# A change to a kernel

A Trainium2 kernel in raw Bass. Each change is traced through the code before it is run; then its result is given, and at the end why.

## The inputs

From the reference program:

~~~python
kernel_name = 'mk_decoder_preln_d1_seqx_r2_da12f2'
~~~

The reference program's inputs, by name, type and shape:

~~~text
x: float32 [8, 224, 512]
ctx_768: float32 [8, 750, 384]
L0_attn_w_qkv: float32 [2048, 512]
L0_attn_w_gated: float32 [1024, 512]
L0_attn_w_proj: float32 [512, 1024]
L0_attn_decay: float32 [8]
L0_xattn_Wq: float32 [512, 512]
L0_xattn_Wk: float32 [384, 512]
L0_xattn_Wv: float32 [384, 512]
L0_xattn_Wo: float32 [512, 512]
L0_xattn_bo: float32 [512]
L0_ffn_w1: float32 [2048, 512]
L0_ffn_b1: float32 [2048]
L0_ffn_w2: float32 [512, 2048]
L0_ffn_b2: float32 [512]
L0_ffn_gamma: float32 [512]
L0_ffn_beta: float32 [512]
~~~

## The kernel

This version passes the check below. Parts that the changes do not touch are left out, as marked.

~~~python
from contextlib import ExitStack
import numpy as np
import concourse.bass as bass
from concourse import mybir
F32 = mybir.dt.float32
F32R = mybir.dt.float32r
BF16 = mybir.dt.bfloat16
ALU = mybir.AluOpType
ACT = mybir.ActivationFunctionType
AX = mybir.AxisListType
NB, T, D = 8, 224, 512
TT = 112
H = 8
DK, DV = 64, 128
SC, DC = 750, 384
ST = 125
NST = SC // ST
KC = D // 128
CC = DC // 128
# ... lines 20 to 37 left out
def build(nc, x, ctx_t, wa, wp, wb, w1, w2, decay, bo, b1, b2, gamma, beta, ident, xpos, bits, out):
    g_scr = nc.dram_tensor("g_scr", (NB, 128, H, T), F32, kind="Internal").ap()
    pw_scr = nc.dram_tensor("pw_scr", (H, T + TT), F32, kind="Internal").ap()
    x1_scr = nc.dram_tensor("x1_scr", (NB, T, D), F32, kind="Internal").ap()
    x2_scr = nc.dram_tensor("x2_scr", (NB, T, D), F32, kind="Internal").ap()
    x2_flat = x2_scr.rearrange("b t d -> (b t) d").rearrange("(n p) d -> n p d", p=128)
    out_flat = out.rearrange("b t d -> (b t) d").rearrange("(n p) d -> n p d", p=128)
    stack = ExitStack()
    with stack:
        def alloc(into, name, shape, dt):
            return into.enter_context(nc.sbuf_tensor(name, shape, dt))
# ... lines 49 to 60 left out
        xb = alloc(pa, "xb", [TT, 2, D], F32)
# ... lines 62 to 77 left out
        gn_ve = small[:, 160:176].rearrange("p (g t h) -> p g t h", g=2, t=2)
        gn_rs = small[:, 176:192].rearrange("p (g t h) -> p g t h", g=2, t=2)
        gn_nm = small[:, 192:208].rearrange("p (g t h) -> p g t h", g=2, t=2)
        w_scan = alloc(pa, "w_scan", [128, 1024], F32)
        qk_raw = alloc(pa, "qk_raw", [128, 2, 2 * T], F32)
        qk_sin = alloc(pa, "qk_sin", [128, 2, 2 * T], F32)
        qk_cos = alloc(pa, "qk_cos", [128, 2, 2 * T], F32)
        land = ExitStack()
        wa_raw = alloc(land, "wa_raw", [128, 2, KC, 512], F32)
        land.close()
        gate = alloc(pa, "gate", [128, H, T], F32)
        s_f = alloc(pa, "s_f", [TT, 2, T + TT], F32)
        s_hi = alloc(pa, "s_hi", [TT, 2, T + TT], F32R)
        s_lo = alloc(pa, "s_lo", [TT, 2, T + TT], F32R)
        alloc(pa, "land_rest", [128, 2 * KC * 512 - H * T - 3 * 2 * (T + TT)], F32)
        g_f = alloc(pa, "g_f", [128, H, T], F32)
        pa.close()
        nrm_rows = nrm[:, :, :, :].rearrange("p t h n -> p (t h n)")
        pw_bit = nrm_rows[0:1, 0:NBIT * H].rearrange("p (b h) -> p b h", b=NBIT)
        pw_dec = nrm_rows[0:1, 64:64 + NBIT * H].rearrange("p (b h) -> p b h", b=NBIT)
        pw_exp = nrm_rows[0:1, 128:128 + NBIT * H].rearrange("p (b h) -> p b h", b=NBIT)
        pw_zero = nrm_rows[0:1, 1024:1024 + H * TT].rearrange("p (h n) -> p h n", h=H)
        pw_row = g_f[0:1, :, :]
        pw_rev = dmat[0:1, :, :]
        d_rev = nrm_rows[:, 0:H * T].rearrange("p (h t) -> p h t", h=H)
        pw = ExitStack()
        wb_hi = alloc(pw, "wb_hi", [128, 14, 512], F32R)
        wb_lo = alloc(pw, "wb_lo", [128, 14, 512], F32R)
        w1_q = alloc(pw, "w1_q", [128, KC, HID], BF16)
        w2_q = alloc(pw, "w2_q", [128, HC, D], BF16)
        wq_inv = alloc(pw, "wq_inv", [128, 2], F32)
        w_mean = alloc(pw, "w_mean", [128, 2], F32)
        pa2 = ExitStack()
        w_raw = alloc(pa2, "w_raw", [128, 2, 2048], F32)
        wp_hi = alloc(pa2, "wp_hi", [128, H, 512], F32R)
        wp_lo = alloc(pa2, "wp_lo", [128, H, 512], F32R)
        g_in = alloc(pa2, "g_in", [128, 2, H, T], F32)
        g_hi = alloc(pa2, "g_hi", [128, 2, H, T], F32R)
        g_lo = alloc(pa2, "g_lo", [128, 2, H, T], F32R)
        xr = alloc(pa2, "xr", [TT, 2, D], F32)
        xo = alloc(pa2, "xo", [TT, 2, D], F32)
        w_t1 = alloc(pa2, "w_t1", [128, 2048], F32)
# ... lines 120 to 125 stand in the diff
        xn2 = alloc(pb, "xn2", [TT, 2, D], F32)
        yt_hi = alloc(pb, "yt_hi", [128, KC, T], F32R)
        yt_lo = alloc(pb, "yt_lo", [128, KC, T], F32R)
        q_hi = alloc(pb, "q_hi", [128, KC, T], F32R)
        q_lo = alloc(pb, "q_lo", [128, KC, T], F32R)
        k_hi = alloc(pb, "k_hi", [128, KC, SC], F32R)
        k_lo = alloc(pb, "k_lo", [128, KC, SC], F32R)
        v_cat = alloc(pb, "v_cat", [ST, NST, 4, 4, DK], F32R)
        ctx_raw = alloc(pb, "ctx_raw", [128, CC, SC], F32)
        o_f = alloc(pb, "o_f", [128, KC, T], F32)
# ... lines 136 to 142 stand in the diff
        bl_rs = small2[:, 18:20]
        negmax = small2[:, 32:48].rearrange("p (t h) -> p t h", t=2)
        rsum = small2[:, 48:64].rearrange("p (t h) -> p t h", t=2)
        rinv = small2[:, 64:80].rearrange("p (t h) -> p t h", t=2)
        pc = ExitStack()
        c_hi = alloc(pc, "c_hi", [128, CC, SC], F32R)
        c_lo = alloc(pc, "c_lo", [128, CC, SC], F32R)
        pc.close()
        prob = alloc(pb, "prob", [TT, 2, 2, SC], F32)
        pt_hi = alloc(pb, "pt_hi", [ST, 3, 2 * T], F32R)
# ... lines 153 to 163 stand in the diff
        xq_t = alloc(ph, "xq_t", [128, 2, KC, 128], BF16)
        h_f = alloc(ph, "h_f", [128, 2, HID], F32)
        h_g = alloc(ph, "h_g", [128, 2, HID], F32)
        hq = alloc(ph, "hq", [128, 2, HID], BF16)
        hq_t = alloc(ph, "hq_t", [128, 2, HC, 128], BF16)
        cout = alloc(ph, "cout", [128, 2, D], F32)
# ... lines 170 to 175 stand in the diff
        const_in = sem("const_in")
        wa_in = [sem("wa_in0"), sem("wa_in1")]
        wa_split_hi = sem("wa_split_hi")
        wa_split_lo = sem("wa_split_lo")
        d_pow = sem("d_pow")
        d_step = sem("d_step")
        d_scr = sem("d_scr")
        d_in = sem("d_in")
        d_mat = sem("d_mat")
        held_dve = sem("held_dve")
        held_pool = sem("held_pool")
        init = sem("init")
        x_in = sem("x_in")
        ln_stats = sem("ln_stats")
        ln_var = sem("ln_var")
        ln_eps = sem("ln_eps")
        ln_rstd = sem("ln_rstd")
        xn_done = sem("xn_done")
        xt_full = sem("xt_full")
        xt_hi_done = sem("xt_hi_done")
        xt_lo_done = sem("xt_lo_done")
        qk_full = sem("qk_full")
        qk_raw_done = sem("qk_raw_done")
        qk_shuf = sem("qk_shuf")
        qk_sin_done = sem("qk_sin_done")
        qk_cos_done = sem("qk_cos_done")
        qk_rot = sem("qk_rot")
        qk_hi_done = sem("qk_hi_done")
        qk_lo_done = sem("qk_lo_done")
        v_full = sem("v_full")
        v_hi_done = sem("v_hi_done")
        v_lo_done = sem("v_lo_done")
        s_full = sem("s_full")
        s_mul = sem("s_mul")
        s_hi_done = sem("s_hi_done")
        s_lo_done = sem("s_lo_done")
        pv_done = sem("pv_done")
        gn_stats = sem("gn_stats")
        gn_var = sem("gn_var")
        gn_eps = sem("gn_eps")
        gn_rstd = sem("gn_rstd")
# ... lines 217 to 232 left out
        wf_q = sem("wf_q")
# ... lines 234 to 240 left out
        x1_out = sem("x1_out")
        bo_in = sem("bo_in")
        b_x_in = sem("b_x_in")
# ... lines 244 to 255 left out
        c_in = sem("c_in")
        c_hi_done = sem("c_hi_done")
        c_lo_done = sem("c_lo_done")
# ... lines 259 to 281 left out
        x2_done = sem("x2_done")
        x2_out = sem("x2_out")
        f_const = sem("f_const")
        f_bias = sem("f_bias")
        f_init = sem("f_init")
        f_in = [sem("f_in0"), sem("f_in1")]
        f_vec = sem("f_vec")
        f_var = sem("f_var")
        f_eps = sem("f_eps")
        f_rstd = sem("f_rstd")
# ... lines 292 to 406 left out
        def a_act():
            act = nc.scalar
            def w_hi_part(n):
                act.wait_ge(wa_in[n % 2], 16 * (n // 2 + 1))
                act.activation(wa_hi[:, :, n, :], wa_raw[:, n % 2, :, :], ACT.Copy).then_inc(wa_split_hi, 1)
# ... lines 412 to 428 left out
                for t in range(2):
                    for h in range(4):
                        bank, cols = head_bank(t, 4 * g + h)
                        m = act.activation(nrm[:, t, 4 * g + h, :], P[:TT, bank, cols], ACT.Identity,
                                           bias=gn_nm[:, g, t, h:h + 1], scale=gn_rs[:, g, t, h:h + 1])
                m.then_inc(nrm_done, 1)
            def w_abs(b, k):
                act.wait_ge(scan_in, 32 * b + 16 * k + 16)
                act.activation(w_scan[:, :], w_scan[:, :], ACT.Abs, accum_out=w_part[:, k:k + 1]).then_inc(scan_abs, 1)
            def body(b, more):
                for u in range(4):
                    if u == 3:
                        w_abs(b, 0)
                    act.wait_ge(v_full, 4 * b + u + 1)
                    act.activation(v_hi[:, u // 2, (u % 2) * 512:(u % 2 + 1) * 512], P[:TT, RING[u], :], ACT.Copy).then_inc(v_hi_done, 1)
                for u in range(4):
                    if u == 3:
                        w_abs(b, 1)
                    act.wait_ge(gate_full, 4 * b + u + 1)
                    act.activation(gate[:, 2 * u:2 * u + 2, :].rearrange("p c t -> p (c t)"), P[:, RING[u], 0:2 * T], ACT.Silu).then_inc(gate_done, 1)
                for h in range(H):
                    act.wait_ge(s_mul, 8 * b + h + 1)
                    if h >= 2:
                        act.wait_ge(pv_done, 8 * b + h - 1)
                    act.activation(s_hi[:, h % 2, :], s_f[:, h % 2, :], ACT.Copy).then_inc(s_hi_done, 1)
                if more:
                    x_hi(b + 1)
                    qk_copy(b + 1, 0)
                normalise(b, 0)
                if more:
                    qk_copy(b + 1, 1)
                    qk_split(b + 1, 0)
                    qk_copy(b + 1, 2)
                normalise(b, 1)
                if more:
                    qk_copy(b + 1, 3)
                    qk_split(b + 1, 1)
                    qk_split(b + 1, 2)
                    qk_split(b + 1, 3)
            act.sem_inc(nrm_done, A_LN0)
            w_hi_part(0)
# ... lines 470 to 485 stand in the diff
            body(NB - 1, False)
        def a_dve():
            dve = nc.vector
            dve.sem_inc(g_done, G0)
            def ln_stats_part(b):
                dve.wait_ge(x_in, 16 * b + 16)
                for t in range(2):
                    dve.bn_stats(ln_st[:, t, :], xb[:, t, :]).then_inc(ln_stats, 1)
                for t in range(2):
                    dve.wait_ge(ln_stats, 2 * b + t + 1)
                    dve.sem_inc(held_dve, 1)
                    dve.bn_aggr(ln_mv[:, t, :], ln_st[:, t, :]).then_inc(ln_var, 1)
            def ln_scale_part(b):
                dve.wait_ge(ln_rstd, b + 1)
                for t in range(2):
                    dve.tensor_scalar(xb[:, t, :], xb[:, t, :], ln_mv[:, t, 0:1], ln_rs[:, t:t + 1], ALU.subtract, ALU.mult).then_inc(xn_done, 1)
            def w_lo_part(n):
                dve.wait_ge(wa_split_hi, n + 1)
                dve.tensor_tensor(wa_lo[:, :, n, :], wa_raw[:, n % 2, :, :], raw(wa_hi[:, :, n, :]), ALU.subtract).then_inc(wa_split_lo, 1)
            def x_lo(b):
                for t in range(2):
                    dve.wait_ge(xt_hi_done, 2 * b + t + 1)
                    tile = slice(t * TT, (t + 1) * TT)
                    dve.tensor_tensor(xt_lo[:, :, tile], P[:, 4 + t, 0:KC * TT].rearrange("p (c t) -> p c t", c=KC),
                                      raw(xt_hi[:, :, tile]), ALU.subtract).then_inc(xt_lo_done, 1)
            def rot_step(b, u):
                if u >= 2:
                    w = u - 2
                    dve.wait_ge(qk_hi_done, 4 * b + w + 1)
                    out_ = qk_lo[:, w // 2, 2 * (w % 2):2 * (w % 2) + 2, :].rearrange("p c t -> p (c t)")
                    hi_ = qk_hi[:, w // 2, 2 * (w % 2):2 * (w % 2) + 2, :].rearrange("p c t -> p (c t)")
                    dve.tensor_tensor(out_, qk_sin[:, w % 2, :], raw(hi_), ALU.subtract).then_inc(qk_lo_done, 1)
                if u < 4:
                    dve.wait_ge(qk_raw_done, 4 * b + u + 1)
                    if u >= 2:
                        dve.wait_ge(qk_lo_done, 4 * b + u - 1)
                    dve.sem_inc(held_dve, 1)
                    dve.stream_shuffle(qk_sin[:, u % 2, :], qk_raw[:, u % 2, :], SWAP).then_inc(qk_shuf, 1)
                    dve.wait_ge(qk_shuf, 4 * b + u + 1)
                    table = tab[:, 2 * (u // 2) + 1, 2 * (u % 2):2 * (u % 2) + 2, :].rearrange("p c t -> p (c t)")
                    dve.tensor_tensor(qk_sin[:, u % 2, :], qk_sin[:, u % 2, :], table, ALU.mult).then_inc(qk_sin_done, 1)
                if 1 <= u < 5:
                    w = u - 1
                    dve.wait_ge(qk_sin_done, 4 * b + w + 1)
                    dve.wait_ge(qk_cos_done, 4 * b + w + 1)
                    dve.tensor_tensor(qk_sin[:, w % 2, :], qk_sin[:, w % 2, :], qk_cos[:, w % 2, :], ALU.add).then_inc(qk_rot, 1)
# ... lines 532 to 545 left out
            def body(b, more):
# ... lines 547 to 549 left out
                    dve.tensor_tensor(v_lo[:, u // 2, half], P[:TT, RING[u], :], raw(v_hi[:, u // 2, half]), ALU.subtract).then_inc(v_lo_done, 1)
                if more:
                    ln_stats_part(b + 1)
                    ln_scale_part(b + 1)
                for h in range(H + 1):
                    if h < H:
                        dve.wait_ge(s_full, 8 * b + h + 1)
                        if h >= 2:
                            dve.wait_ge(s_lo_done, 8 * b + h - 1)
                        dve.tensor_tensor(s_f[:, h % 2, 0:T], P[:TT, RING[h % 4], 0:T], dmat[:, h, :], ALU.mult)
                        dve.tensor_tensor(s_f[:, h % 2, T:T + TT], P[:TT, RING[h % 4], T:T + TT], dmat[:, h, 0:TT], ALU.mult).then_inc(s_mul, 1)
                    if h >= 1:
                        w = h - 1
                        dve.wait_ge(s_hi_done, 8 * b + w + 1)
                        dve.tensor_tensor(s_lo[:, w % 2, :], s_f[:, w % 2, :], raw(s_hi[:, w % 2, :]), ALU.subtract).then_inc(s_lo_done, 1)
                head_stats(b, 0, 0)
                if more:
                    x_lo(b + 1)
                head_stats(b, 0, 1)
                head_mean(b, 0)
                head_stats(b, 1, 0)
                head_stats(b, 1, 1)
                head_mean(b, 1)
                head_shift(b, 0)
                if more:
                    rot_step(b + 1, 0)
                head_shift(b, 1)
                if more:
                    rot_step(b + 1, 1)
                    rot_step(b + 1, 2)
                dve.wait_ge(g_out, 16 * b + 16)
                for u in range(4):
                    dve.wait_ge(t_full, 4 * b + u + 1)
                    dve.wait_ge(gate_done, 4 * b + u + 1)
                    dve.tensor_tensor(g_f[:, 2 * u:2 * u + 2, :].rearrange("p c t -> p (c t)"), P[:, RING[u], 0:2 * T],
                                      gate[:, 2 * u:2 * u + 2, :].rearrange("p c t -> p (c t)"), ALU.mult).then_inc(g_done, 1)
                if more:
                    for u in range(3, 6):
                        rot_step(b + 1, u)
            ln_stats_part(0)
            ln_scale_part(0)
            w_lo_part(0)
# ... lines 592 to 603 stand in the diff
                have = 2 ** k
                more = min(have, T - have)
                dve.wait_ge(d_step, k + 1)
                dve.tensor_tensor(pw_row[:, :, have:have + more], pw_row[:, :, 0:more],
# ... lines 608 to 615 stand in the diff
            with dve.Fori(0, NB - 1) as b:
                body(b, True)
            body(NB - 1, False)
        def a_pe():
            pe = nc.tensor
            def x_transposes(b):
                for t in range(2):
                    pe.wait_ge(xn_done, 2 * b + t + 1)
                    if not isinstance(b, int):
                        pe.wait_ge(s_mul, 8 * b - 1 + t)
                    for c in range(KC):
                        m = pe.transpose(P[:, 4 + t, c * TT:(c + 1) * TT], xb[:, t, c * 128:(c + 1) * 128], idn[:TT, :TT])
                    m.then_inc(xt_full, 1)
            def qk_products(b):
                pe.wait_ge(xt_lo_done, 2 * b + 2)
                for u in range(4):
                    if isinstance(b, int):
                        pe.wait_ge(wa_split_lo, u // 2 + 1)
                    for j in range(2):
                        n = 4 * (u // 2) + 2 * (u % 2) + j
                        for c in range(KC):
                            cols = slice((n % 4) * 128, (n % 4 + 1) * 128)
                            m = mm3(pe, P[:, RING[u], j * T:(j + 1) * T], wa_hi[:, c, n // 4, cols], wa_lo[:, c, n // 4, cols],
                                    xt_hi[:, c, :], xt_lo[:, c, :], c == 0, c == KC - 1)
                    m.then_inc(qk_full, 1)
            def body(b, more):
                for u in range(4):
                    pe.wait_ge(qk_raw_done, 4 * b + u + 1)
                    pe.wait_ge(g_done, G0 + 4 * b - 3 + u)
                    pe.wait_ge(wa_split_lo, 3 + u % 2)
                    t, n = u // 2, 2 + u % 2
                    tile = slice(t * TT, (t + 1) * TT)
                    for c in range(KC):
                        m = mm3(pe, P[:TT, RING[u], :], xt_hi[:, c, tile], xt_lo[:, c, tile], wa_hi[:, c, n, :], wa_lo[:, c, n, :],
                                c == 0, c == KC - 1)
                    m.then_inc(v_full, 1)
                for u in range(4):
                    pe.wait_ge(v_lo_done, 4 * b + u + 1)
                    pe.wait_ge(wa_split_lo, 5 + u // 2)
                    for j in range(2):
                        n = 2 * u + j
                        cols = slice((n % 4) * 128, (n % 4 + 1) * 128)
# ... lines 658 to 700 left out
                            m = pe.transpose(P[:, RING[u], j * T + t * TT:j * T + (t + 1) * TT], nrm[:, t, 2 * u + j, :], idn[:TT, :TT])
                    m.then_inc(t_full, 1)
            pe.wait_ge(ident_in, 16)
            x_transposes(0)
            qk_products(0)
            with pe.Fori(0, NB - 1) as b:
                body(b, True)
            body(NB - 1, False)
        WP_LOADS, WB_LOADS = 2, 4
        W_CUTS = [(0, 4), (4, 7), (7, 10), (10, 14)]
        F_PIECES = [(k, c) for k in range(2) for c in range(4)]
        W_USES = WP_LOADS + WB_LOADS + len(F_PIECES)
        def w_source(n):
            if n < WP_LOADS:
                return wp[n * 512:(n + 1) * 512, :].rearrange("(c p) n -> p c n", p=128), 4, 512
            if n < WP_LOADS + WB_LOADS:
                a, b = W_CUTS[n - WP_LOADS]
                return wb[a * 128:b * 128, :].rearrange("(c p) n -> p c n", p=128), b - a, 512
            k, c = F_PIECES[n - WP_LOADS - WB_LOADS]
            if k == 0:
                return w1[c * 128:(c + 1) * 128, :].rearrange("(c p) n -> p c n", p=128), 1, HID
            return w2[c * 512:(c + 1) * 512, :].rearrange("(c p) n -> p c n", p=128), 4, 512
        def w_place(n):
            _, chunks, width = w_source(n)
            return w_raw[:, n % 2, 0:chunks * width].rearrange("p (c n) -> p c n", c=chunks)
        def w_target(hi, n):
            if n < WP_LOADS:
                return (wp_hi if hi else wp_lo)[:, 4 * n:4 * n + 4, :]
            a, b = W_CUTS[n - WP_LOADS]
            return (wb_hi if hi else wb_lo)[:, a:b, :]
        N_SPLIT = WP_LOADS + WB_LOADS
        W_SPLIT_AT = ((2, 3), (4, 5), (), (), (), (), (), ())
        F_QUANT_AT = ((), (), (0,), (1,), (2,), (3, 4), (5, 6), (7,))
        X10 = 4
        def a2_sync():
            sp = nc.sync
            sp.wait_ge(t_full, 4 * NB)
            sp.wait_ge(g_out, 16 * NB + 16)
            sp.dma_start(xr[:, :, :], x[0].rearrange("(t p) d -> p t d", p=TT)).then_inc(xr_in, 16)
            def pair(j, last):
                for k in range(2):
# ... lines 742 to 747 stand in the diff
                        sp.dma_start(xr[:, :, :], x[2 * j + k + 1].rearrange("(t p) d -> p t d", p=TT)).then_inc(xr_in, 16)
# ... lines 749 to 754 stand in the diff
            pool.wait_ge(g_out, 16 * NB + 16)
            pool.memset(ones[:, :], 1.0).then_inc(ones_done, 1)
            for n in range(WP_LOADS, W_USES):
                pool.wait_ge(w_used[n % 2], n // 2)
                pool.dma_start(w_place(n), w_source(n)[0]).then_inc(w_in[n % 2], 16)
        def w_arrived(eng, n):
            if n < WP_LOADS:
                eng.wait_ge(wp_in[n], 16)
            else:
                eng.wait_ge(w_in[n % 2], 16 * (n // 2))
        def a2_act():
            act = nc.scalar
            def w_hi_part(n):
                w_arrived(act, n)
                act.activation(w_target(True, n), w_place(n), ACT.Copy).then_inc(w_hi_done, 1)
            act.wait_ge(pv_done, 8 * NB)
            for n in range(WP_LOADS):
                w_hi_part(n)
            act.wait_ge(t_full, 4 * NB)
            for b in range(NB):
                act.wait_ge(g_back[b % 2], 16 * (b // 2 + 1))
                if b >= 2:
                    act.wait_ge(y_full, 2 * b - 2)
                act.activation(g_hi[:, b % 2, :, :], g_in[:, b % 2, :, :], ACT.Copy).then_inc(gs_hi, 1)
                for n in W_SPLIT_AT[b]:
                    w_hi_part(n)
        def a2_dve():
            dve = nc.vector
            dve.sem_inc(x1_done, X10)
            def w_lo_part(n):
                dve.wait_ge(w_hi_done, n + 1)
                dve.tensor_tensor(w_target(False, n), w_place(n), raw(w_target(True, n)), ALU.subtract).then_inc(w_used[n % 2], 1)
            def f_quant(m):
                n = N_SPLIT + m
                k, c = F_PIECES[m]
                w_arrived(dve, n)
                if m >= 1:
                    dve.wait_ge(wf_q, 3 * m)
                dve.tensor_scalar(w_t1[:, :], w_raw[:, n % 2, :], wq_inv[:, k:k + 1], -1.0, ALU.mult, ALU.max).then_inc(wf_q, 1)
                dve.wait_ge(wf_q, 3 * m + 1)
                dve.sem_inc(w_used[n % 2], 1)
                dve.tensor_scalar(w_t1[:, :], w_t1[:, :], 1.0, MAGIC, ALU.min, ALU.add).then_inc(wf_q, 1)
                dve.wait_ge(wf_q, 3 * m + 2)
                dst = w1_q[:, c, :] if k == 0 else w2_q[:, 4 * c:4 * c + 4, :].rearrange("p c n -> p (c n)")
                dve.tensor_scalar(dst, w_t1[:, :], MAGIC, None, ALU.subtract).then_inc(wf_q, 1)
            def f_scale():
                dve.wait_ge(wf_tot, 1)
                dve.tensor_scalar(w_mean[:, :], P[:, 4, 0:2], 1.0 / (D * HID), EPS, ALU.mult, ALU.max).then_inc(wf_scale, 1)
# ... lines 803 to 805 left out
            for n in range(WP_LOADS):
                w_lo_part(n)
            for b in range(NB):
# ... lines 809 to 812 left out
                for n in W_SPLIT_AT[b]:
                    w_lo_part(n)
                if b == 0:
                    f_scale()
                for m in F_QUANT_AT[b]:
                    f_quant(m)
            residual_a2(NB - 1)
        def residual_a2(b):
            dve = nc.vector
            dve.wait_ge(xr_in, 16 * b + 16)
            if b >= 1:
                dve.wait_ge(x1_out, 16 * b)
            for t in range(2):
                dve.wait_ge(y_full, 2 * b + t + 1)
                dve.tensor_tensor(xo[:, t, :], P[:TT, 2 * (b % 2) + t, :], xr[:, t, :], ALU.add).then_inc(x1_done, 1)
        def a2_pe():
            pe = nc.tensor
            pe.wait_ge(scan_sum, 2 * NB + 1)
            pe.wait_ge(ones_done, 1)
            pe.wait_ge(g_done, G0 + 4 * NB)
            pe.matmul(P[:, 4, 0:2], ones[:, :], w_acc[:, :], start=True, stop=True).then_inc(wf_tot, 1)
            pe.wait_ge(w_used[0], 1)
            pe.wait_ge(w_used[1], 1)
            def pair(j):
                for k in range(2):
                    pe.wait_ge(gs_lo, 2 * j + k + 1)
                    for t in range(2):
                        pe.wait_ge(x1_done, 4 * j + 2 * k + t + 1)
                        tile = slice(t * TT, (t + 1) * TT)
                        for c in range(H):
                            m = mm3(pe, P[:TT, 2 * k + t, :], g_hi[:, k, c, tile], g_lo[:, k, c, tile], wp_hi[:, c, :], wp_lo[:, c, :],
                                    c == 0, c == H - 1)
                        m.then_inc(y_full, 1)
            with pe.Fori(0, NB // 2 - 1) as j:
                pair(j)
            pair(NB // 2 - 1)
        X20 = 2
        NT = 3 * H
        K_WIDE = (376, 374)
        K_HALF = (slice(0, 376), slice(376, SC))
        KV_BANK = (6, 7, 4, 5)
        on_hi, on_lo = k_hi[:, :, 0:T], k_lo[:, :, 0:T]
        def score_row(t):
            return P[:TT, 2 * t:2 * t + 2, :].rearrange("p b n -> p (b n)")[:, 0:SC]
# ... lines 857 to 873 stand in the diff
            sp.wait_ge(x2_done, X20 + 2 * b + 2)
            sp.dma_start(x2_scr[b].rearrange("(t p) d -> p t d", p=TT), xs[:, :, :]).then_inc(x2_out, 16)
        def b_pool():
            pool = nc.gpsimd
            pool.sem_inc(x2_out, 16)
            def ln(b):
                pool.wait_ge(b_var, 2 * b + 2)
                pool.sem_inc(held_pool, 1)
                pool.tensor_scalar(bl_ve, bl_mv[:, :, 1], EPS, None, ALU.add).then_inc(b_eps, 1)
                pool.wait_ge(b_eps, b + 1)
                pool.tensor_tensor(bl_rs, bl_ve, mhalf[:TT, 0:2], ALU.pow).then_inc(b_rstd, 1)
            def residual(b):
                pool.wait_ge(x2_out, 16 * b + 16)
                for t in range(2):
                    pool.wait_ge(b_xn, 2 * b + t + 1)
                    pool.tensor_tensor(xs[:, t, :], xc[:, t, :], bo_b[:, :], ALU.add).then_inc(b_xbias, 1)
            ln(0)
            with pool.Fori(0, NB - 1) as b:
                residual(b)
                ln(b + 1)
            residual(NB - 1)
        def b_act():
            act = nc.scalar
            def x_hi(b):
                for t in range(2):
                    act.wait_ge(b_xt_full, 2 * b + t + 1)
                    act.activation(yt_hi[:, :, t * TT:(t + 1) * TT],
                                   P[:, 2 + t, 0:KC * TT].rearrange("p (c t) -> p c t", c=KC), ACT.Copy).then_inc(b_xt_hi, 1)
            def q_hi_part(b):
                for u in range(2):
                    act.wait_ge(b_q_full, 2 * b + u + 1)
                    act.activation(q_hi[:, 2 * u:2 * u + 2, :].rearrange("p c t -> p (c t)"), P[:, 4 + u, 0:2 * T], ACT.Copy,
                                   scale=QK_SCALE).then_inc(b_q_hi, 1)
            def c_hi_part(b, c):
                act.activation(c_hi[:, c, :], ctx_raw[:, c, :], ACT.Copy).then_inc(c_hi_done, 1)
            def body(b, prefetch):
                for u in range(8):
                    act.wait_ge(k_full, 8 * b + u + 1)
                    act.activation(k_hi[:, u // 2, K_HALF[u % 2]], P[:, KV_BANK[u % 4], 0:K_WIDE[u % 2]], ACT.Copy).then_inc(k_hi_done, 1)
                for s in range(NST):
                    act.wait_ge(bv_full, NST * b + s + 1)
                    act.activation(v_cat[:, s, :, 0:4:3, :], P[:ST, KV_BANK[s % 4], :].rearrange("p (c j d) -> p c j d", c=4, j=2),
# ... lines 916 to 927 left out
                def o_half(h):
                    act.wait_ge(o_full, NT * b + 3 * h + 3)
                    here, there = slice((h % 2) * DK, (h % 2 + 1) * DK), slice((1 - h % 2) * DK, (2 - h % 2) * DK)
                    act.activation(o_tmp[here, :], P[there, 7, (h % 2) * T:(h % 2 + 1) * T], ACT.Copy).then_inc(o_tmp_done, 1)
# ... lines 932 to 948 left out
                if prefetch:
                    x_hi(b + 1)
                    act.wait_ge(c_in, 16 * b + 32)
# ... lines 952 to 961 left out
            act.wait_ge(c_in, 16)
# ... lines 963 to 968 left out
        def b_dve():
            dve = nc.vector
            def ln_stats_part(b):
                dve.wait_ge(b_x_in, 16 * b + 16)
                for t in range(2):
                    dve.bn_stats(bl_st[:, t, :], xc[:, t, :]).then_inc(b_stats, 1)
# ... lines 975 to 978 left out
            def ln_scale_part(b):
                dve.wait_ge(b_rstd, b + 1)
                for t in range(2):
                    dve.tensor_scalar(xn2[:, t, :], xc[:, t, :], bl_mv[:, t, 0:1], bl_rs[:, t:t + 1], ALU.subtract, ALU.mult).then_inc(b_xn, 1)
# ... lines 983 to 993 left out
            def c_lo_part(b, c):
                dve.wait_ge(c_hi_done, CC * b + c + 1)
                dve.tensor_tensor(c_lo[:, c, :], ctx_raw[:, c, :], raw(c_hi[:, c, :]), ALU.subtract).then_inc(c_lo_done, 1)
            def body(b, prefetch):
# ... lines 998 to 1033 left out
                dve.tensor_copy(r_x[:, :, :, :].rearrange("p t h d -> p (t h) d"),
                                small2[:, 64:80].rearrange("p (n d) -> p n d", d=1).broadcast_to([TT, 2 * H, DK])).then_inc(r_exp, 1)
# ... lines 1036 to 1056 left out
            dve.wait_ge(bo_in, 16)
# ... lines 1058 to 1066 left out
        def b_pe():
# ... lines 1068 to 1084 left out
            def body(b, prefetch):
                for u in range(8):
# ... lines 1087 to 1091 left out
                    for c in range(CC):
                        if u == 0:
                            pe.wait_ge(c_lo_done, CC * b + c + 1)
# ... lines 1095 to 1136 left out
                            q, o = slice((s % 2) * T, (s % 2 + 1) * T), slice((h % 2) * T, (h % 2 + 1) * T)
                            pe.matmul(P[:, 7, o], v, pt_hi[:, g, q], start=s == 0, stop=False)
                            m = pe.matmul(P[:, 7, o], v, pt_lo[:, g, q], start=False, stop=s == NST - 1)
                        m.then_inc(o_full, 1)
                scores(0, 0)
                scores(0, 1)
                for h in range(1, H):
                    scores(h, 0)
                    if h >= 2:
                        outputs(h - 2)
                    transposes(h - 1)
                    scores(h, 1)
                outputs(H - 2)
                transposes(H - 1)
                pe.wait_ge(r_exp, b + 1)
                for t in range(2):
                    for c in range(KC):
                        m = pe.transpose(P[:, t, c * TT:(c + 1) * TT], r_x[:, t, 2 * c:2 * c + 2, :].rearrange("p h d -> p (h d)"),
                                         idn[:TT, :TT])
                    m.then_inc(r_full, 1)
                if prefetch:
                    x_transposes(b + 1)
                outputs(H - 1)
                if prefetch:
                    q_products(b + 1)
                pe.wait_ge(on_lo_done, b + 1)
                for t in range(2):
                    tile = slice(t * TT, (t + 1) * TT)
                    for c in range(KC):
                        m = mm3(pe, P[:TT, t, :], on_hi[:, c, tile], on_lo[:, c, tile], wb_hi[:, WO + c, :], wb_lo[:, WO + c, :],
                                c == 0, c == KC - 1)
                    m.then_inc(z_full, 1)
            pe.wait_ge(x1_done, X10 + 2 * NB)
            x_transposes(0)
            q_products(0)
            with pe.Fori(0, NB - 1) as b:
                body(b, True)
            body(NB - 1, False)
        NV = 13
        NH = 9
        def c_sync():
            sp = nc.sync
# ... lines 1179 to 1188 stand in the diff
                sp.dma_start(cx[:, k, :], x2_flat[t]).then_inc(f_in[k], 16)
            def store(j, k):
                t = 2 * j + k
                sp.wait_ge(f_y, t + 1)
                sp.dma_start(out_flat[t], cout[:, k, :]).then_inc(f_out[k], 16)
            load(1, 0)
            load(1, 1)
            with sp.Fori(0, FT // 2 - 2) as j:
                for k in range(2):
                    store(j, k)
                    load(j + 2, k)
            for j in (FT // 2 - 2, FT // 2 - 1):
                for k in range(2):
                    store(j, k)
            for k in range(2):
# ... lines 1204 to 1210 stand in the diff
            pool.memset(magic[:, :], MAGIC).then_inc(f_init, 1)
            pool.tensor_copy(idb[:, :], idn[:, :]).then_inc(f_init, 1)
            pool.wait_ge(f_const, 32)
            def scale(j, k):
                t = 2 * j + k
                for n in range(2):
                    pool.wait_ge(f_var, 2 * t + n + 1)
                    pool.sem_inc(held_pool, 1)
                    pool.tensor_scalar(cs[:, k, 16 + n:17 + n], cs[:, k, 13 + 2 * n:14 + 2 * n], EPS, None, ALU.add).then_inc(f_eps, 1)
                    pool.wait_ge(f_eps, 2 * t + n + 1)
                    pool.tensor_tensor(cs[:, k, 18 + n:19 + n], cs[:, k, 16 + n:17 + n], mhalf[:, 0:1], ALU.pow).then_inc(f_rstd, 1)
            def affine(j, k):
                t = 2 * j + k
                pool.wait_ge(f_vec, NV * t + 6)
                pool.tensor_tensor(cn[:, k, :], cn[:, k, :], gam_b[:, :], ALU.mult).then_inc(f_gam, 1)
                pool.wait_ge(f_gam, 2 * t + 1)
                pool.tensor_tensor(cn[:, k, :], cn[:, k, :], bet_b[:, :], ALU.add).then_inc(f_gam, 1)
            def residual(j, k):
                pool.wait_ge(f_out[k], 16 * j + 16)
                pool.tensor_tensor(cout[:, k, :], cx[:, k, :], b2_b[:, :], ALU.add).then_inc(f_res, 1)
            def step(j, k):
                scale(j + 1, k)
                residual(j + k, 1 - k)
                affine(j + 1, k)
            scale(0, 0)
            affine(0, 0)
            pool.wait_ge(f_bias, 32)
            residual(0, 0)
            scale(0, 1)
            affine(0, 1)
            with pool.Fori(0, FT // 2 - 1) as j:
                step(j, 0)
                step(j, 1)
            residual(FT // 2 - 1, 1)
        def c_act():
            act = nc.scalar
            act.wait_ge(f_init, 2)
            def x_out(j, k):
                t = 2 * j + k
                act.wait_ge(f_xt_full, t + 1)
                act.activation(xq_t[:, k, :, :].rearrange("p c n -> p (c n)"), bank_bf(6)[:, 0:512], ACT.Copy).then_inc(f_xt, 1)
# ... lines 1252 to 1280 left out
        def c_dve():
            dve = nc.vector
            def normal(j, k, part):
                t = 2 * j + k
                v, base = cs[:, k, :], NV * t
                if part == 0:
                    dve.wait_ge(f_in[k], 16 * j + 16)
                    dve.bn_stats(v[:, 0:6], cx[:, k, :]).then_inc(f_vec, 1)
# ... lines 1289 to 1293 left out
                elif part == 1:
                    dve.wait_ge(f_rstd, 2 * t + 1)
                    dve.tensor_scalar(cn[:, k, :], cx[:, k, :], v[:, 12:13], v[:, 18:19], ALU.subtract, ALU.mult).then_inc(f_vec, 1)
# ... lines 1297 to 1320 left out
            def piece(j, k, q):
# ... lines 1322 to 1324 left out
                dve.scalar_tensor_tensor(h_f[:, k, cols], P[:, q, :], cs[:, k, 24:25], b1_b[:, cols], ALU.mult, ALU.add).then_inc(f_h, 1)
# ... lines 1326 to 1365 left out
            dve.wait_ge(f_bias, 32)
# ... lines 1367 to 1450 left out
def xpos_tables():
    f = np.float32
    scale_vec = (np.arange(0, D, 2, dtype=f) + f(0.4 * D)) / f(1.4 * D)
    pos = np.arange(T, dtype=f)
    scale = scale_vec.astype(np.float64)[None, :] ** (pos[:, None] / f(512.0)).astype(np.float64)
    half = D // 2
    inv_freq = (1.0 / 10000.0 ** (np.arange(half, dtype=np.float64) / half)).astype(f)
    angle = (pos[:, None] * inv_freq[None, :]).astype(np.float64)
    sign = np.where(np.arange(D) % 2 == 0, -1.0, 1.0)
# ... lines 1460 to 1465 left out
def kernel(x, ctx_768, L0_attn_w_qkv, L0_attn_w_gated, L0_attn_w_proj, L0_attn_decay, L0_xattn_Wq, L0_xattn_Wk,
# ... lines 1467 to 1471 left out
    arrays = {
        "x": x, "ctx_t": np.asarray(ctx_768).transpose(0, 2, 1),
        "wa": wa.reshape(D, 6, 512), "wp": np.asarray(L0_attn_w_proj).T,
        "wb": np.concatenate([L0_xattn_Wq, L0_xattn_Wk, L0_xattn_Wv, L0_xattn_Wo], axis=0),
        "w1": np.asarray(L0_ffn_w1).T, "w2": np.asarray(L0_ffn_w2).T,
        "decay": L0_attn_decay, "bo": L0_xattn_bo, "b1": L0_ffn_b1, "b2": L0_ffn_b2,
        "gamma": L0_ffn_gamma, "beta": L0_ffn_beta,
# ... lines 1479 to 1482 left out
    for name, a in arrays.items():
        a = np.ascontiguousarray(a)
        data[f"in_{name}"] = a
        args.append(nc.dram_tensor(f"in_{name}", a.shape, mybir.dt.from_np(a.dtype), kind="ExternalInput").ap())
    out = nc.dram_tensor("out", (NB, T, D), F32, kind="ExternalOutput").ap()
    build(nc, *args, out)
    return run_bass_kernel_spmd(nc, [data], core_ids=[0]).results[0]["out"]
~~~

## The check

Each version is built for the chip and then run in the instruction-level simulator with its race detector on. The run must end, and the outputs must be finite and agree with the reference within bounds. A version can fail by a data race, a semaphore race, a deadlock, NaN or inf, wrong values, a read of memory that it has not written, or a refusal by the build. The simulator fills memory that was never written with NaN and refuses most reads of bytes that still belong to an earlier tile.

## Change 1, to the kernel above

~~~diff
--- before.py
+++ after.py
@@ -120,6 +120,7 @@
         ones = alloc(pa2, "ones", [128, 128], F32)
         pa2.close()
         pb = ExitStack()
+        small2 = alloc(pb, "small2", [TT, 128], F32)
         bo_b = alloc(pb, "bo_b", [TT, D], F32)
         xc = alloc(pb, "xc", [TT, 2, D], F32)
         xs = alloc(pb, "xs", [TT, 2, D], F32)
@@ -136,7 +137,6 @@
         o_tmp = alloc(pb, "o_tmp", [128, T], F32)
         r_b = alloc(pb, "r_b", [128, KC, T], F32)
         r_x = alloc(pb, "r_x", [TT, 2, H, DK], F32)
-        small2 = alloc(pb, "small2", [TT, 128], F32)
         bl_st = small2[:, 0:12].rearrange("p (t n) -> p t n", t=2)
         bl_mv = small2[:, 12:16].rearrange("p (t n) -> p t n", t=2)
         bl_ve = small2[:, 16:18]
@@ -153,11 +153,8 @@
         pt_lo = alloc(pb, "pt_lo", [ST, 3, 2 * T], F32R)
         pb.close()
         ph = ExitStack()
-        gam_b = alloc(ph, "gam_b", [128, D], F32)
-        bet_b = alloc(ph, "bet_b", [128, D], F32)
         b1_b = alloc(ph, "b1_b", [128, HID], F32)
         b2_b = alloc(ph, "b2_b", [128, D], F32)
-        cx = alloc(ph, "cx", [128, 2, D], F32)
         cn = alloc(ph, "cn", [128, 2, D], F32)
         cr = alloc(ph, "cr", [128, 2, D], F32)
         xq = alloc(ph, "xq", [128, 2, D], BF16)
@@ -170,6 +167,10 @@
         idb = alloc(ph, "idb", [128, 128], BF16)
         magic = alloc(ph, "magic", [128, 1], F32)
         cs = alloc(ph, "cs", [128, 2, 64], F32)
+        alloc(ph, "skip", [128, 303], F32)
+        cx = alloc(ph, "cx", [128, 2, D], F32)
+        gam_b = alloc(ph, "gam_b", [128, D], F32)
+        bet_b = alloc(ph, "bet_b", [128, D], F32)
         ph.close()
         pw.close()
         ident_in = sem("ident_in")
@@ -470,16 +471,17 @@
             x_hi(0)
             w_hi_part(1)
             qk_copy(0, 0)
+            w_hi_part(2)
             qk_copy(0, 1)
+            w_hi_part(3)
             qk_split(0, 0)
             qk_copy(0, 2)
             qk_split(0, 1)
-            w_hi_part(2)
             qk_copy(0, 3)
+            w_hi_part(4)
             qk_split(0, 2)
             qk_split(0, 3)
-            for n in range(3, 6):
-                w_hi_part(n)
+            w_hi_part(5)
             act.wait_ge(wa_split_lo, 6)
             with act.Fori(0, NB - 1) as b:
                 body(b, True)
@@ -592,12 +594,15 @@
             x_lo(0)
             w_lo_part(1)
             dve.wait_ge(const_in, CONSTS)
-            for u in range(4):
-                rot_step(0, u)
+            rot_step(0, 0)
             w_lo_part(2)
+            rot_step(0, 1)
+            w_lo_part(3)
+            rot_step(0, 2)
+            rot_step(0, 3)
+            w_lo_part(4)
             rot_step(0, 4)
             rot_step(0, 5)
-            w_lo_part(3)
             dve.memset(pw_row[:, :, 0:1], QK_SCALE).then_inc(d_step, 1)
             dve.wait_ge(d_pow, 1)
             for k in range(NBIT):
@@ -608,8 +613,7 @@
                                   pw_bit[:, k, :].rearrange("p (h n) -> p h n", n=1).broadcast_to([1, H, more]), ALU.mult).then_inc(d_step, 1)
             dve.wait_ge(d_step, NBIT + 1)
             dve.tensor_copy(pw_rev, pw_row[:, :, ::-1]).then_inc(d_step, 1)
-            for n in range(4, 6):
-                w_lo_part(n)
+            w_lo_part(5)
             dve.wait_ge(d_in, 16)
             dve.tensor_copy(dmat[:, :, :], d_rev[:, :, ::-1]).then_inc(d_mat, 1)
             dve.wait_ge(d_mat, 1)
@@ -742,6 +746,8 @@
                     if not last:
                         sp.wait_ge(gs_lo, 2 * j + k + 1)
                         sp.dma_start(g_in[:, k, :, :], g_scr[2 * j + k + 2]).then_inc(g_back[k], 16)
+                    if last and k == 1:
+                        b_first_loads()
                     sp.wait_ge(x1_done, X10 + 4 * j + 2 * k + 2)
                     sp.dma_start(x1_scr[2 * j + k].rearrange("(t p) d -> p t d", p=TT), xo[:, :, :]).then_inc(x1_out, 16)
                     if not last or k == 0:
@@ -749,6 +755,12 @@
             with sp.Fori(0, NB // 2 - 1) as j:
                 pair(j, False)
             pair(NB // 2 - 1, True)
+        def b_first_loads():
+            sp = nc.sync
+            sp.wait_ge(wf_q, 21)
+            sp.dma_start(bo_b[:, :], bo.rearrange("(a n) -> a n", a=1).broadcast_to([TT, D])).then_inc(bo_in, 16)
+            sp.wait_ge(x1_out, 16 * (NB - 1))
+            sp.dma_start(xc[:, :, :], x1_scr[0].rearrange("(t p) d -> p t d", p=TT)).then_inc(b_x_in, 16)
         def a2_pool():
             pool = nc.gpsimd
             pool.wait_ge(t_full, 4 * NB)
@@ -857,17 +869,20 @@
         def b_sync():
             sp = nc.sync
             sp.wait_ge(y_full, 2 * NB)
-            sp.wait_ge(wf_q, 24)
+            sp.dma_start(ctx_raw[:, :, :], ctx_t[0].rearrange("(c p) s -> p c s", p=128)).then_inc(c_in, 16)
             sp.wait_ge(x1_out, 16 * NB)
-            sp.dma_start(bo_b[:, :], bo.rearrange("(a n) -> a n", a=1).broadcast_to([TT, D])).then_inc(bo_in, 16)
-            sp.dma_start(xc[:, :, :], x1_scr[0].rearrange("(t p) d -> p t d", p=TT)).then_inc(b_x_in, 16)
-            sp.dma_start(ctx_raw[:, :, :], ctx_t[0].rearrange("(c p) s -> p c s", p=128)).then_inc(c_in, 16)
             with sp.Fori(0, NB - 1) as b:
                 sp.wait_ge(c_lo_done, 3 * b + 3)
                 sp.dma_start(ctx_raw[:, :, :], ctx_t[b + 1].rearrange("(c p) s -> p c s", p=128)).then_inc(c_in, 16)
                 sp.wait_ge(b_xbias, 2 * b + 2)
                 sp.dma_start(xc[:, :, :], x1_scr[b + 1].rearrange("(t p) d -> p t d", p=TT)).then_inc(b_x_in, 16)
                 b_store(b)
+            sp.wait_ge(c_lo_done, 3 * NB)
+            sp.wait_ge(x2_out, 16 * NB)
+            for t in range(2):
+                sp.dma_start(cx[:, t, :], x2_flat[t]).then_inc(f_in[t], 16)
+            for dst, src in ((gam_b, gamma), (bet_b, beta)):
+                sp.dma_start(dst[:, :], src.rearrange("(a n) -> a n", a=1).broadcast_to([128, D])).then_inc(f_const, 16)
             b_store(NB - 1)
         def b_store(b):
             sp = nc.sync
@@ -1179,10 +1194,8 @@
             sp.wait_ge(x2_out, 16 * NB + 16)
             sp.wait_ge(z_full, 2 * NB)
             sp.wait_ge(b_xbias, 2 * NB)
-            for t in range(2):
-                sp.dma_start(cx[:, t, :], x2_flat[t]).then_inc(f_in[t], 16)
-            for dst, src, there in ((gam_b, gamma, f_const), (bet_b, beta, f_const), (b1_b, b1, f_bias), (b2_b, b2, f_bias)):
-                sp.dma_start(dst[:, :], src.rearrange("(a n) -> a n", a=1).broadcast_to([128, src.shape[0]])).then_inc(there, 16)
+            for dst, src in ((b1_b, b1), (b2_b, b2)):
+                sp.dma_start(dst[:, :], src.rearrange("(a n) -> a n", a=1).broadcast_to([128, src.shape[0]])).then_inc(f_bias, 16)
             def load(j, k):
                 t = 2 * j + k
                 sp.wait_ge(f_res, t - 1)
@@ -1204,7 +1217,6 @@
                 sp.wait_ge(f_out[k], 16 * (FT // 2) + 16)
         def c_pool():
             pool = nc.gpsimd
-            pool.wait_ge(x2_out, 16 * NB + 16)
             pool.wait_ge(z_full, 2 * NB)
             pool.sem_inc(f_out[0], 16)
             pool.sem_inc(f_out[1], 16)
~~~

### Trace

1. Hunks in order.
 - small2 moves to the head of pb.
 - In ph, gam_b, bet_b and cx move behind cs and a 303-word "skip".
 - a_act and a_dve interleave w_hi_part/w_lo_part 2 to 5 with the rotation steps (wa_split_hi, wa_split_lo).
 - a2_sync gains b_first_loads (bo_b, xc; wf_q, x1_out).
 - b_sync issues ctx_raw's first load after y_full only, and loads cx, gam_b, bet_b before b_store(NB-1).
 - c_sync keeps only b1_b and b2_b.
 - c_pool drops its x2_out wait.

2. Weight reordering. Could it deadlock? ACT order: hi1, copy0, hi2, copy1, hi3, split0, copy2, split1, copy3, hi4, split2, split3, hi5. DVE order: lo1, rot0, lo2, rot1, lo3, rot2, rot3, lo4, rot4, rot5, lo5. rot1 needs copy1, which precedes hi3. lo3 needs hi3. split0 needs the add in rot1. rot2 needs split0. rot3 needs split1 and copy3, both before hi4. rot4 needs split2, after hi4, and hi4 waits on neither lo4 nor rot4. rot5 needs split3, whose qk_rot comes from rot4. The part indices stay increasing, so `wa_split_hi, n + 1` still counts correctly. The wa loads' own slot waits are left out; with two slots, load 4 would want lo2 and load 5 lo3, both earlier. No cycle appears.

3. Byte map of pa2, offsets from its base. w_raw 0–16384 (slot 0 is 0–8192), wp_hi to 32768, wp_lo to 49152, g_in to 63488, g_hi to 77824, g_lo to 92160, xr to 96256, xo 96256–100352, w_t1 to 108544, ones to 109056.

4. pb from the same base. small2 0–512, bo_b to 2560, xc to 6656, xs 6656–10752, xn2 to 14848, yt_hi/yt_lo to 22016, q to 29184, k_hi to 41184, k_lo to 53184, v_cat to 77760, ctx_raw 77760–86760, o_f 86784–90368, o_tmp to 91264, r_b to 94848, r_x to 98944. The pc stack then places c_hi at 98944–107944.

5. ph, with HID 2048. b1_b 0–8192, b2_b to 10240, cn 10240–14336, cr to 18432, xq and xq_t to 22528, h_f to 38912, h_g to 55296, hq and hq_t to 71680, cout to 75776, idb to 76032, magic to 76036, cs 76064–76576, skip to 77788, cx 77792–81888, gam_b to 83936, bet_b to 85984. The last three fit inside ctx_raw.

6. b_first_loads. Does bo_b or xc hit live w_raw? Both lie in slot 0. The last slot-0 piece is n=12, m=6; its read completes at wf_q 19, and the wait is 21. Piece n=13 sits in slot 1, at 8192 and up. `x1_out` at 16*7=112 is reached by stores 0 to 6 only, all complete by then. This closes.

7. Early cx. Rows 0 to 255 of x2 belong to batches 0 and 1. x2_out starts at 16 and stores 0 to 6 bring it to 128, exactly the wait `16 * NB`. `c_lo_done` at 24 means every read of ctx_raw is over, since each c_lo_part waits for its c_hi. The destination itself is safe.

8. First ctx_raw load. Is its destination free? 77760–86760 lies in the tail of g_hi and in g_lo, and y_full 16 says the last matmuls have read them. The destination is free. But the removed order also covered what the load's arrival unlocks: formerly c_in 16 implied x1_out 128 and wf_q 24.

9. What does c_in 16 now allow? In b_act, `act.wait_ge(c_in, 16)` admits c_hi_part(0, c), which writes c_hi from 98944. xo[:, 1, :] is 98304–100352, so bytes 98944–100352 are shared. The store `sp.dma_start(x1_scr[2 * j + k]..., xo[:, :, :])` for batch 7 reads them. SP issues that store, waits y_full 16 (already met), and issues the ctx load without waiting for x1_out 128. The Trainium skill's DMA page says completion is not ordered between DMAs, even on one queue; only the full semaphore count shows an end. So c_in 16 does not show the xo store finished.

10. Could another chain carry x1_out 128 to ACT? PE starts b_pe on x1_done, which is DVE's write of xo, not the store's read. The batch-0 xc load waits x1_out 112 only. The 128 wait stands on SP after the ctx load, before the Fori, and its first effect is the ctx load for b=1. c_hi(0) precedes that. The lines after ACT's c_in wait are left out, and no x1_out wait is printed on ACT. The question stays open as an unordered write against a DMA read.

11. w_t1 overlaps c_hi too. DVE's f_quant(7) comes before residual_a2(7) on its queue, and the batch-7 store waits x1_done 20, so ACT's write follows DVE's queue order there. This one is weaker and not needed.

12. Early f_in and f_const in phase C. The old f_in came after x2_out 144. Now DVE's normal(0,0) waits f_in[0] 16 and f_rstd 1 before it writes cn. Pool's path to f_rstd 1 has z_full, f_const 32 and f_var. None carries the batch-7 x2 store. cn[:, 0, :] is 10240–12288 and xs ends at 10752, so part 1's write of cn hits 512 bytes the store reads. f_bias is still behind x2_out 144. Pool waits for it after affine(0, 0), which also writes cn. DVE's position for that wait relative to normal(0,0) is left out, but Pool's affine waits only f_vec 6. A second overlap with the same character.

13. cs and magic fall in v_cat. Pool waits z_full 16, after PE's last read of v_cat. For DVE, the last x2_done additions need z_full; those lines are left out.

14. Weighing. No deadlock, space or value fault shows up. Two writes are unordered with DMA reads: c_hi over xo at the entry of phase B, and cn over xs at the entry of phase C. Values may well survive, since the stores are short, but the race detector works on order. The forecast is a data race, met first between ACT's c_hi(0) and the batch-7 store of xo.

Verdict before the run: it fails with a data race (chance of passing: 10 in 100).

### Result

The version failed with a data race.

~~~text
RaceCondition: Single-core race (core 0)
WRITE(cn) without proper synchronization with prior op READ(xs) that updates x2_out to 144, but this WRITE only waited on x2_out >= 128. The prior op is SDMA packets on HWDGE queue of SP (qSPDynamicHW) engines 0,1,2,3,4,5,6,7,8,9,10,11,12,13,14,15 (#106 on engine 0).
Prior Instruction I-245 :  SP DMACopy wait:S[x2_done]>=18 out=[dt.float32@x2_scr_set+802816:[[512, 112], [57344, 2], [1, 512]]] in=[dt.float32@xs_set:[[1024, 112], [512, 2], [1, 512]]] queue=qSPDynamicHW mode=Copy oob_is_err=True cce_op=AluOpType.bypass single_packet=False ant_dge_precooked=True  update:S[x2_out]+=16
Current Instruction I-2592 : DVE TensorScalarPtr wait:S[f_rstd]>=1 out=[dt.float32@cn_set:[[1024, 128], [1, 512]]] in=[dt.float32@cx_set:[[1024, 128], [1, 512]], dt.float32@cs_set+12:[[128, 128], [1, 1]], dt.float32@cs_set+18:[[128, 128], [1, 1]]] op0=AluOpType.subtract reverse0=False op1=AluOpType.mult reverse1=False apply_transpose=False is_tensor_scalar_addr=False is_scalar_tensor_tensor=False is_tensor_tensor_scan=False negate_second_output=False  update:S[f_vec]++1
~~~

## Trying a fix

Step 12 found this fault. The message's WRITE(cn), I-2592, is `normal(0, 0, 1)`; I-245 is the batch-7 store of xs, ending at x2_out 144. Dropping c_pool's wait left f_rstd 1 behind only 128. Restoring it before `scale(0, 0)` covers both cn writers and spares `f_init`.

~~~diff
--- before.py
+++ after.py
@@ -1224,4 +1224,5 @@
             pool.tensor_copy(idb[:, :], idn[:, :]).then_inc(f_init, 1)
             pool.wait_ge(f_const, 32)
+            pool.wait_ge(x2_out, 16 * NB + 16)
             def scale(j, k):
                 t = 2 * j + k
~~~

x2_out ends at 16 + 8 * 16 = 144, so the wait can be met; f_rstd 1 then carries the store's end to DVE. Steps 9 and 10's overlap should be safe: the xo store precedes the ctx load on the same rings, and a later packet's write follows an earlier packet's read. No space changes. The risk is a left-out phase C write that relied on the old f_in order. Chance of passing: 88 in 100.

The patched version passed the check.

The pass confirms that f_rstd 1 now reaches DVE behind the store's end, in the simulator only: the patched version was not run on a chip. The patch cures the fault. The early loads, Pool's `f_init` writes and the new layout stay; given up is any overlap of Pool's first `scale`, whose cs writes do not need the wait, with that store. A wait in DVE before its cn write would be narrower; it was not tried, and that it also covers Pool's `affine` rests on the left-out `f_vec` increments.

## Why change 1 failed

The rule, from the Trainium skill's DMA page, is that the full completion count shows a DMA done. A write over its source must be ordered after its read, by that count or by another order that shows the read over. Loads queued ahead of a store say nothing about its read. Before the change two waits gave this order: one in `c_sync` ahead of its loads, one at the head of `c_pool`. The change moved the `cx`, `gam_b` and `bet_b` loads ahead of the first, which still stands, and dropped the second. A chip could store overwritten x2 values; not run.

The trace in hindsight. The verdict was right, but its leading pair was wrong. Step 12 found the reported one.

Step 9 draws the wrong conclusion. Its "So c_in 16 does not show the xo store finished" is false for the hazard here, the store's read of `xo`: for that read `c_in` 16 is enough. Within one ring, a later packet's write comes after an earlier packet's read. Both transfers sit on SP's queue, and 112 and 128 partitions both give 16 engines. Step 10's "The question stays open as an unordered write against a DMA read" is false for the same reason: no `x1_out` 128 is needed there.

Step 12's "same character" is false: the `xs` store is issued after the first `f_in` loads, not before.

Step 14's "Two writes are unordered with DMA reads" and "met first between ACT's c_hi(0)" are false: of the two, only `cn` is written without order against a DMA read of the same bytes. The patched version keeps the `c_hi`/`xo` overlap and passes, in line with that rule.

Step 2 leaned on left-out wa load waits; the pass settles it for the simulator.

To carry over. When loads move ahead of the last store and buffers are laid out again, check in bytes every later write against that store's source. A load issued before the store cannot show its read done, while the full count of one issued after it on the same queue and engines can.
